# A change to a kernel

A Trainium2 kernel in Tile for eight cores. Each change is traced through the code before it is run; then its result is given, and at the end why.

## The inputs

From the reference program:

~~~python
kernel_name = 'mk_recurrent_d2_jaxref_r8_69b37c'
~~~

The reference program's inputs, by name, type and shape, before any split over the cores:

~~~text
L0_attn_x: bfloat16 [8, 512, 128]
L0_attn_Wq: bfloat16 [128, 128]
L0_attn_bq: bfloat16 [128]
L0_attn_Wk: bfloat16 [128, 128]
L0_attn_bk: bfloat16 [128]
L0_attn_Wv: bfloat16 [128, 128]
L0_attn_bv: bfloat16 [128]
L0_ffn_gate: bfloat16 [128, 8]
L0_ffn_W1: bfloat16 [8, 128, 256]
L0_ffn_b1: bfloat16 [8, 256]
L0_ffn_W2: bfloat16 [8, 256, 128]
L0_ffn_b2: bfloat16 [8, 128]
L1_attn_norm_w: bfloat16 [128]
L1_attn_in_proj_w: bfloat16 [512, 128]
L1_attn_conv_w: bfloat16 [256, 4]
L1_attn_conv_b: bfloat16 [256]
L1_attn_x_proj_w: bfloat16 [40, 256]
L1_attn_dt_proj_w: bfloat16 [256, 8]
L1_attn_dt_proj_b: bfloat16 [256]
L1_attn_A_log: bfloat16 [256, 16]
L1_attn_D: bfloat16 [256]
L1_attn_out_proj_w: bfloat16 [128, 256]
L1_ffn_centroids: bfloat16 [8, 128]
L1_ffn_gamma: bfloat16 [8, 128]
L1_ffn_beta: bfloat16 [8, 128]
L1_ffn_W1: bfloat16 [8, 512, 128]
L1_ffn_b1: bfloat16 [8, 512]
L1_ffn_W2: bfloat16 [8, 128, 512]
L1_ffn_b2: bfloat16 [8, 128]
~~~

## The kernel

This version passes the check below. Lines that stand in the diff are not repeated here, as marked.

~~~python
import concourse.bass as bass
from concourse import mybir
from concourse.masks import make_identity
from contextlib import ExitStack
F32 = mybir.dt.float32
BF = mybir.dt.bfloat16
HF = mybir.dt.float16
AF = mybir.ActivationFunctionType
OP = mybir.AluOpType
AX = mybir.AxisListType
EPS = 1e-5
NEG = -1.0e30
T, D, TB = 512, 128, 4
E0, H0 = 8, 256
E1, F1 = 8, 512
DI, NS = 256, 16
def input_shard_spec():
    return {"L0_attn_x": (("core_a", "core_b", "hbm"), None, None)}
def kernel(tc, ins, outs):
    nc = tc.nc
    V, S, G, PE, SP = nc.vector, nc.scalar, nc.gpsimd, nc.tensor, nc.sync
    out = outs[0]
    with ExitStack() as ctx:
        cst = ctx.enter_context(tc.tile_pool(name="cst", bufs=1))
# ... lines 25 to 36 stand in the diff
        def con(shape, dt, name):
# ... lines 38 to 55 stand in the diff
            t = con([128, n], BF, name)
            eng.memset(t[:], 0.0)
            return t
# ... lines 59 to 114 stand in the diff
                V.bn_stats(st[:, k, :], src[:, t, :])
            for k, t in enumerate(tbs):
# ... lines 117 to 160 stand in the diff
            lg = sb([128, TB, 8], F32, "lg")
            V.tensor_tensor(lg[:], plg[:, 32:40].unsqueeze(1).to_broadcast([128, TB, 8]), b3(mv0[:, :, 0]), op=OP.mult)
            V.tensor_tensor(lg[:], plg[:, 0:32].rearrange("p (t e) -> p t e", e=8), lg[:], op=OP.subtract)
            m1 = sb([128, TB], F32, "m1")
            V.tensor_reduce(m1[:], lg[:], axis=AX.X, op=OP.max)
            dl = sb([128, TB, 8], F32, "dl")
            V.tensor_tensor(dl[:], lg[:], b3(m1[:]), op=OP.subtract)
            V.tensor_tensor(dl[:], dl[:], b3(r0[:]), op=OP.mult)
            ex0 = sb([128, TB, 8], F32, "ex0")
            S.activation(ex0[:], dl[:], AF.Exp)
            eq = sb([128, TB, 8], F32, "eq")
            V.tensor_scalar(eq[:], dl[:], 0.0, NEG, op0=OP.is_ge, op1=OP.mult)
            V.tensor_tensor(eq[:], eq[:], dl[:], op=OP.add)
            m2 = sb([128, TB], F32, "m2")
            V.tensor_reduce(m2[:], eq[:], axis=AX.X, op=OP.max)
            mk = sb([128, TB, 8], F32, "mk")
            V.tensor_tensor(mk[:], dl[:], b3(m2[:]), op=OP.is_ge)
            yield
            V.tensor_tensor(mk[:], mk[:], ex0[:], op=OP.mult)
            ssum = sb([128, TB], F32, "ssum")
            V.tensor_reduce(ssum[:], mk[:], axis=AX.X, op=OP.add)
            zsum = sb([128, TB], F32, "zsum")
            V.tensor_reduce(zsum[:], ex0[:], axis=AX.X, op=OP.add)
            V.scalar_tensor_tensor(ssum[:], zsum[:], 1e-12, ssum[:], op0=OP.mult, op1=OP.max)
            V.reciprocal(ssum[:], ssum[:])
            V.tensor_tensor(wgt[:], mk[:], b3(ssum[:]), op=OP.mult)
            V.tensor_copy(wgp[:, :, 0:8], wgt[:])
            yield
# ... lines 189 to 318 stand in the diff
        for i in range(2):
            for k in range(4):
                G.tensor_scalar(cdg[:, i, k, :], idb[:], cw32[:, i, k:k + 1], 1.0, op0=OP.mult, op1=OP.mult)
        ddg = con([128, 2, 128], HF, "ddg")
        for i in range(2):
            G.tensor_scalar(ddg[:, i, :], idb[:], vcol[:, 19 + i:20 + i], 0.5, op0=OP.mult, op1=OP.mult)
        cvw = con([128, 2, 4, 128], HF, "cvw")
        zw, wot = con([128, 2, 128], HF, "zw"), con([128, 2, 128], HF, "wot")
        xpt = con([128, 2, 128], HF, "xpt")
        dtpt = con([128, DI], BF, "dtpt")
        cgt = con([128, 24], F32, "cgt")
        centh = con([128, 8], BF, "centh")
        wdt = con([128, 2, DI], HF, "wdt")
        dtpp = con([128, 2, 128], BF, "dtpp")
        G.memset(dtpp[:], 0.0)
        G.tensor_copy(dtpp[:, :, 0:8], dtp[:])
        xpz = con([128, DI], BF, "xpz")
        G.memset(xpz[:], 0.0)
        G.tensor_copy(xpz[0:8, :], xpn[0:8, :])
        G.memset(xpt[:], 0.0)
        def prep1():
            for i in range(2):
                p = ps("pcw")
                mm(p[:], winp[:, i, :], cdg[:, i, :, :].rearrange("p k d -> p (k d)"))
                S.mul(cvw[:, i, :, :].rearrange("p k d -> p (k d)"), p[:], vcol[:, 16:17])
        def prep2():
            p = ps("pzw")
            for i in range(2):
                mm(p[:, i * 128:(i + 1) * 128], winp[:, 2 + i, :], idb[:])
                mm(p[:, 256 + i * 128:384 + i * 128], wout[:, i * 128:(i + 1) * 128], idb[:])
            S.mul(zw[:].rearrange("p i d -> p (i d)"), p[:, 0:256], vcol[:, 16:17])
            S.mul(wot[:].rearrange("p i d -> p (i d)"), p[:, 256:512], 0.5)
            p = ps("pxp")
            for i in range(2):
                mm(p[:, i * 128:(i + 1) * 128], xpn[:, i * 128:(i + 1) * 128], idb[:])
                mm(p[:, 256 + i * 128:384 + i * 128], dtpp[:, i, :], idb[:])
            S.copy(dtpt[:], p[:, 256:512])
            S.mul(xpt[:, :, 0:40], p[:, 0:256].rearrange("p (i d) -> p i d", d=128)[:, :, 0:40], 0.5)
        def prep3():
            p = ps("pwd")
# ... lines 359 to 387 stand in the diff
        G.memset(bet8[:], 0.0)
# ... lines 389 to 396 stand in the diff
                mm(p[:], cvw[:, i, k, :], hnt[:, 1 + k:1 + k + T], k == 0, False)
            mm(p[:], cbr[:, i * 128:(i + 1) * 128], ones[:], False, True)
# ... lines 399 to 415 stand in the diff
        pdt, cls = [], []
        for i in range(2):
            p = ps("pdt")
            for j in range(2):
                mm(p[:], wdt[:, j, i * 128:(i + 1) * 128], xi[:, j, :], j == 0, j == 1)
            pdt.append(p)
        pc = ps("pc")
        for i in range(2):
            mm(pc[:], xpt[:, i, :], xi[:, i, :], i == 0, i == 1)
        pbt = ps("pbt")
        for t in range(TB):
            for i in range(2):
                mm(pbt[:, t * 16:(t + 1) * 16], xi[:, i, t * 128:(t + 1) * 128], xpt[:, i, 8:24], i == 0, i == 1)
        for i in range(2):
            cl = rot.tile([128, T], F32, name="cl", tag="th")
            V.tensor_scalar(cl[:], pdt[i][:], vcol[:, 17 + i:18 + i], 40.0, op0=OP.add, op1=OP.min)
            S.activation(cl[:], cl[:], AF.Exp)
            S.activation(cl[:], cl[:], AF.Ln, bias=1.0)
            cls.append(cl)
            if i == 0:
                csb = sb([128, T], HF, "csb")
                S.copy(csb[0:40, :], pc[0:40, :])
                cdr = nc.dram_tensor("cdr", [NS, T], HF)
                SP.dma_start(out=cdr[:, :], in_=csb[24:40, :])
                crep = sb([128, NS, T], HF, "crep")
                for q in range(8):
# ... lines 442 to 447 stand in the diff
        bd = sb([128, 8, TB, 128, 2], HF, "bd", "big")
        def mk_bd(sp):
            V.tensor_tensor(bd[:, sp, :, :, :], id2[:].unsqueeze(1).to_broadcast([128, TB, 128, 2]),
                            bt[:, :, 2 * sp:2 * sp + 2].unsqueeze(2).to_broadcast([128, TB, 128, 2]), op=OP.mult)
        def delta(i):
            V.scalar_tensor_tensor(dlt[:, i, :], pdt[i][:], vcol[:, 17 + i:18 + i], cls[i][:], op0=OP.add, op1=OP.max)
            V.scalar_tensor_tensor(du[:, i, :], dlt[:, i, :], 0.5, xi[:, i, :], op0=OP.mult, op1=OP.mult)
            p2 = ps("pdu")
            for t in range(TB):
                mm(p2[:, t * 128:(t + 1) * 128], du[:, i, t * 128:(t + 1) * 128], idh[:])
            S.copy(dut[:, :, i * 128:(i + 1) * 128], p2[:].rearrange("p (t d) -> p t d", d=128))
        mk_bd(0)
        delta(0)
        mk_bd(1)
        delta(1)
# ... lines 463 to 494 stand in the diff
            V.tensor_reduce(mx[:], sc, axis=AX.X, op=OP.max)
            V.tensor_tensor(ohp[:, :, 0:8], sc, b3(mx[:]), op=OP.is_ge)
            yield
            p = ps("poh")
            for t in range(TB):
                mm(p[:, t * 128:(t + 1) * 128], ohp[:, t, :], idh[:])
            oht = sb([128, T], HF, "oht")
            S.copy(oht[:].rearrange("p (c b) -> p b c", b=TB), p[:].rearrange("p (b c) -> p b c", b=TB))
            mdr = nc.dram_tensor("mdr", [E1, T], HF)
            SP.dma_start(out=mdr[:, :], in_=oht[0:8, :])
# ... lines 505 to 513 stand in the diff
            V.tensor_scalar(al[:], al[:], 1.0, None, op0=OP.add)
            V.reciprocal(al[:], al[:])
            am = sb([128, TB, 8], F32, "am")
            V.tensor_tensor(am[:], ohp[:, :, 0:8], b3(al[:]), op=OP.mult)
            V.tensor_copy(amp[:, :, 0:8], am[:])
            yield
            p = ps("pam")
            for t in range(TB):
                mm(p[:, t * 128:(t + 1) * 128], amp[:, t, :], idh[:])
            amT = sb([128, T], HF, "amT")
            S.copy(amT[:], p[:])
            yield
            p = ps("pb1")
            for e in range(E1):
                mm(p[:], bet8[:, e, :], w11t[:, 0, e * F1:(e + 1) * F1], e == 0, False)
            mm(p[:], idb[:], b11[:], False, True)
            S.copy(b1f[:], p[:])
            yield
            xm = sb([128, E1, T], HF, "xm")
            for e in range(E1):
                V.tensor_tensor(xm[:, e, :], hnt[:, 4:T + 4], mrep[:, e, :], op=OP.mult)
                yield
            a1 = sb([128, 4, T], HF, "a1")
            for f in range(4):
                p = ps("pu1")
                for e in range(E1):
                    mm(p[:], w11g[:, e, f * 128:(f + 1) * 128], xm[:, e, :], e == 0, False)
                    if e == 3:
                        yield
                mm(p[:], b1f[:, f * 128:(f + 1) * 128], oht[:], False, True)
                S.activation(a1[:, f, :], p[:], AF.Relu)
                yield
            acc = ps("pffn", "acc")
            a1r = a1[:].rearrange("p f (c b) -> p f b c", b=TB)
            pend = []
            def flush():
                while pend:
                    t, hf, yw = pend.pop(0)
                    sl = slice(t * 128, (t + 1) * 128)
                    for e4 in range(4):
                        mm(acc[:, sl], idh[:], yw[:, e4, :], False, hf == 1 and e4 == 3)
            for t in range(TB):
                sl = slice(t * 128, (t + 1) * 128)
                mm(acc[:, sl], amT[:, sl], b21[:], t == 0, False)
                mm(acc[:, sl], idh[:], xn1[:, t, :], False, False)
                for hf in range(2):
                    p = ps("py1")
                    for f in range(4):
                        mm(p[:], a1r[:, f, t, :], w21t[:, f, hf * 512:(hf + 1) * 512], f == 0, f == 3)
                    flush()
                    yw = rot.tile([128, 4, 128], HF, name="yw")
                    for e4 in range(4):
                        S.mul(yw[:, e4, :], p[:, e4 * 128:(e4 + 1) * 128], am[:, t, hf * 4 + e4:hf * 4 + e4 + 1])
                    pend.append((t, hf, yw))
                    yield
            flush()
            yield
            c40 = con([128, 1], F32, "c40")
            G.memset(c40[:], 40.0)
            sg = sb([128, T], F32, "sg")
            S.activation(sg[:], acc[:], AF.Relu, bias=c40[:])
            S.activation(sg[:], sg[:], AF.Exp, scale=-1.0, bias=c40[:])
            yield
            S.activation(sg[:], sg[:], AF.Ln, bias=1.0)
            S.activation(sg[:], sg[:], AF.Exp, scale=-1.0)
            yield
            g1 = sb([128, T], F32, "g1")
            V.tensor_tensor(g1[:], acc[:], sg[:], op=OP.mult)
# ... lines 582 to 589 stand in the diff
        pbs, das, hs, hcs = {}, {}, {}, {}
        py = {}
        def stage_b(u):
            i, s = divmod(u, NS)
            da = rot.tile([128, T], F32, name="da", bufs=5)
            S.activation(da[:], dlt[:, i, :], AF.Exp, scale=nega[:, i, s:s + 1])
            pb = ps("pb", "pb")
            for t in range(TB):
                mm(pb[:, t * 128:(t + 1) * 128], dut[:, t, i * 128:(i + 1) * 128], bd[:, s // 2, t, :, s % 2])
# ... lines 599 to 607 stand in the diff
            (V if u in DVE_C else G).tensor_tensor(hc[:], h[:], crep[:, s, :], op=OP.mult)
            hcs[u] = hc
# ... lines 610 to 615 stand in the diff
        stage_b(1)
        po = None
        for u in range(N + LAG):
            if u < N:
                stage_s(u)
                if u % 2 == 0 and u // 2 + 2 < 8:
                    mk_bd(u // 2 + 2)
            if u + 2 < N:
                stage_b(u + 2)
            if u - LAG >= 0:
                stage_y(u - LAG)
                if u - LAG == NS - 1:
                    V.tensor_tensor(yz[:, 0, :], py[0][:], zs[:, 0, :], op=OP.mult)
            if u >= 1:
                next(bg, None)
            if 8 <= u:
                next(bg, None)
        for _ in bg:
            pass
        V.tensor_tensor(yz[:, 1, :], py[1][:], zs[:, 1, :], op=OP.mult)
        po = ps("po", "acc")
# ... lines 637 to 643 stand in the diff
        mine = sb([128, T], BF, "mine")
        for k in range(2):
            cs = slice(k * 256, (k + 1) * 256)
            V.tensor_tensor(x2[:, cs], po[:, cs], M["g1"][:, cs], op=OP.mult)
            V.tensor_tensor(mine[:, cs], x2[:, cs], x1f[:, cs], op=OP.add)
        every = sb([128, 8, T], BF, "every")
        with tc.collective(replica_groups=[list(range(8))], shared_outs=[every[:]], sems=1) as cc:
            (recv,) = cc.sems
            cc.remote_dma_broadcast_einops(every[:], mine[:], remote_sem=recv, repeat="R p f -> S p R f")
            cc.wait_inc(recv, 16, acquire=[every[:]])
        SP.dma_start(out=out[:, :, :].rearrange("r (p t) d -> p r (t d)", t=TB), in_=every[:])
~~~

## The check

Each version is built for the chip and then run in the instruction-level simulator with its race detector on. The run must end, and the outputs must be finite and agree with the reference within bounds. A version can fail by a data race, a semaphore race, a deadlock, NaN or inf, wrong values, a read of memory that it has not written, or a refusal by the build. The simulator fills memory that was never written with NaN and refuses most reads of bytes that still belong to an earlier tile. Tile gives a tile its slot at its first write; tiles of one tag take their slots in the order in which the code first writes them, while other ready work may be reordered; a deadlock over slots is found when the kernel is built.

## Change 1, to the kernel above

~~~diff
--- before.py
+++ after.py
@@ -25,12 +25,12 @@
         wk = ctx.enter_context(tc.tile_pool(name="wk", bufs=1))
         rot = ctx.enter_context(tc.tile_pool(name="rot", bufs=4))
         pp = ctx.enter_context(tc.tile_pool(name="pp", bufs=1, space=bass.MemoryType.PSUM))
-        flip = [0]
+        flip, solo = [0], [False]
         def ps(name, tag=None, shape=(128, 512), dt=F32):
             if tag is None:
                 flip[0] += 1
-                tag = ("pa", "pa", "pa", "pb", "pb")[flip[0] % 5]
-            bufs = {"pa": 3, "pb": 2, "acc": 3}[tag]
+                tag = "pa" if solo[0] or flip[0] % 2 else "pb"
+            bufs = {"pa": 3, "pb": 3, "acc": 2}[tag]
             return pp.tile(list(shape), dt, name=name, tag=tag, bufs=bufs)
         def sb(shape, dt, name, tag=None):
             return wk.tile(shape, dt, name=name, tag=tag or name)
@@ -38,18 +38,8 @@
             return cst.tile(shape, dt, name=name)
         def mm(o, a, b, start=True, stop=True):
             PE.matmul(o, lhsT=a, rhs=b, start=start, stop=stop, skip_group_check=True)
+        ctx.enter_context(tc.manual_schedule())
         S.preload_act_table_set("exp_and_others")
-        xb = sb([128, TB, D], BF, "xb")
-        SP.dma_start(out=xb[:], in_=ins["L0_attn_x"][0, :, :].rearrange("(p tb) d -> p tb d", tb=TB))
-        gateb, wq, wkk, wv = con([128, E0], BF, "gateb"), con([128, 128], BF, "wq"), con([128, 128], BF, "wkk"), con([128, 128], BF, "wv")
-        bqc = con([128, 1], BF, "bqc")
-        S.dma_start(out=gateb[:], in_=ins["L0_ffn_gate"][:, :])
-        S.dma_start(out=wq[:], in_=ins["L0_attn_Wq"][:, :])
-        S.dma_start(out=wkk[:], in_=ins["L0_attn_Wk"][:, :])
-        S.dma_start(out=wv[:], in_=ins["L0_attn_Wv"][:, :])
-        w10 = con([128, E0, H0], BF, "w10")
-        for q in range(2):
-            SP.dma_start(out=w10[:, q * 4:q * 4 + 4, :], in_=ins["L0_ffn_W1"][q * 4:q * 4 + 4, :, :].rearrange("e d h -> d e h"))
         wrm = con([128, T], BF, "wrm")
         V.memset(wrm[:], 0.0)
         def zpad(n, name, eng=V):
@@ -59,56 +49,66 @@
         vecs = zpad(128, "vecs")
         b20 = zpad(128, "b20")
         bvr = zpad(128, "bvr")
-        S.dma_start(out=bqc[:], in_=ins["L0_attn_bq"][:].rearrange("(h o) -> h o", o=1))
-        S.dma_start(out=vecs[0:16, :], in_=ins["L0_ffn_b1"][:, :].rearrange("e (j h) -> (e j) h", h=128))
-        ones = con([128, T], BF, "ones")
-        V.memset(ones[:], 1.0)
         idb = con([128, 128], BF, "idb")
         make_identity(nc, idb[:])
+        cgb = zpad(128, "cgb")
+        xpn = zpad(DI, "xpn")
+        cbr = zpad(DI, "cbr")
+        b11 = zpad(F1, "b11")
+        b21 = zpad(128, "b21")
+        nhalf = con([128, 4], F32, "nhalf")
+        V.memset(nhalf[:], -0.5)
+        xb = sb([128, TB, D], BF, "xb")
+        gateb, wq, wkk, wv = con([128, E0], BF, "gateb"), con([128, 128], BF, "wq"), con([128, 128], BF, "wkk"), con([128, 128], BF, "wv")
+        bqc = con([128, 1], BF, "bqc")
+        w10 = con([128, E0, H0], BF, "w10")
+        w20 = con([128, E0, 2, 128], BF, "w20")
+        winp = con([128, 4, 128], BF, "winp")
+        cwb = con([128, 2, 4], BF, "cwb")
+        wout = con([128, DI], BF, "wout")
+        dtp = con([128, 2, 8], BF, "dtp")
+        alog = con([128, 2, NS], BF, "alog")
+        w11t = con([128, 1, E1 * F1], BF, "w11t")
+        w21t = con([128, 4, E1 * 128], BF, "w21t")
+        SP.dma_start(out=xb[:], in_=ins["L0_attn_x"][0, :, :].rearrange("(p tb) d -> p tb d", tb=TB))
+        S.dma_start(out=gateb[:], in_=ins["L0_ffn_gate"][:, :])
+        SP.dma_start(out=wkk[:], in_=ins["L0_attn_Wk"][:, :])
+        S.dma_start(out=wq[:], in_=ins["L0_attn_Wq"][:, :])
+        S.dma_start(out=bqc[:], in_=ins["L0_attn_bq"][:].rearrange("(h o) -> h o", o=1))
+        S.dma_start(out=wv[:], in_=ins["L0_attn_Wv"][:, :])
+        G.dma_start(out=vecs[0:16, :], in_=ins["L0_ffn_b1"][:, :].rearrange("e (j h) -> (e j) h", h=128))
         G.dma_start(out=vecs[16:17, :], in_=ins["L1_attn_norm_w"][:].rearrange("(o h) -> o h", o=1))
         G.dma_start(out=vecs[17:19, :], in_=ins["L1_attn_dt_proj_b"][:].rearrange("(o h) -> o h", o=2))
         G.dma_start(out=vecs[19:21, :], in_=ins["L1_attn_D"][:].rearrange("(o h) -> o h", o=2))
-        G.dma_start(out=bvr[0:1, :], in_=ins["L0_attn_bv"][:].rearrange("(o h) -> o h", o=1))
-        G.dma_start(out=b20[0:8, :], in_=ins["L0_ffn_b2"][:, :])
-        w20 = con([128, E0, 2, 128], BF, "w20")
-        SP.dma_start(out=w20[:], in_=ins["L0_ffn_W2"][:, :, :].rearrange("e (j h) d -> h e j d", h=128))
-        winp = con([128, 4, 128], BF, "winp")
-        SP.dma_start(out=winp[:], in_=ins["L1_attn_in_proj_w"][:, :].rearrange("(i e) d -> e i d", e=128))
-        cwb = con([128, 2, 4], BF, "cwb")
+        for q in range(2):
+            SP.dma_start(out=w10[:, q * 4:q * 4 + 4, :], in_=ins["L0_ffn_W1"][q * 4:q * 4 + 4, :, :].rearrange("e d h -> d e h"))
+        ones = con([128, T], BF, "ones")
+        V.memset(ones[:], 1.0)
+        SP.dma_start(out=bvr[0:1, :], in_=ins["L0_attn_bv"][:].rearrange("(o h) -> o h", o=1))
         SP.dma_start(out=cwb[:], in_=ins["L1_attn_conv_w"][:, :].rearrange("(i e) k -> e i k", e=128))
-        wout = con([128, DI], BF, "wout")
-        SP.dma_start(out=wout[:], in_=ins["L1_attn_out_proj_w"][:, :])
-        dtp = con([128, 2, 8], BF, "dtp")
-        SP.dma_start(out=dtp[:], in_=ins["L1_attn_dt_proj_w"][:, :].rearrange("(i e) k -> e i k", e=128))
-        alog = con([128, 2, NS], BF, "alog")
-        SP.dma_start(out=alog[:], in_=ins["L1_attn_A_log"][:, :].rearrange("(i e) k -> e i k", e=128))
-        xpn = zpad(DI, "xpn", G)
-        cbr = zpad(DI, "cbr", G)
-        cgb = zpad(128, "cgb", G)
-        b11 = zpad(F1, "b11", G)
-        b21 = zpad(128, "b21", G)
-        SP.dma_start(out=xpn[0:40, :], in_=ins["L1_attn_x_proj_w"][:, :])
-        SP.dma_start(out=cbr[0:1, :], in_=ins["L1_attn_conv_b"][:].rearrange("(o h) -> o h", o=1))
         SP.dma_start(out=cgb[0:8, :], in_=ins["L1_ffn_centroids"][:, :])
         SP.dma_start(out=cgb[8:16, :], in_=ins["L1_ffn_gamma"][:, :])
         SP.dma_start(out=cgb[16:24, :], in_=ins["L1_ffn_beta"][:, :])
+        SP.dma_start(out=xpn[0:40, :], in_=ins["L1_attn_x_proj_w"][:, :])
+        SP.dma_start(out=winp[:], in_=ins["L1_attn_in_proj_w"][:, :].rearrange("(i e) d -> e i d", e=128))
+        SP.dma_start(out=dtp[:], in_=ins["L1_attn_dt_proj_w"][:, :].rearrange("(i e) k -> e i k", e=128))
+        SP.dma_start(out=b20[0:8, :], in_=ins["L0_ffn_b2"][:, :])
+        for q in range(2):
+            SP.dma_start(out=w20[:, q * 4:q * 4 + 4, :, :], in_=ins["L0_ffn_W2"][q * 4:q * 4 + 4, :, :].rearrange("e (j h) d -> h e j d", h=128))
+        SP.dma_start(out=wout[:], in_=ins["L1_attn_out_proj_w"][:, :])
+        SP.dma_start(out=alog[:], in_=ins["L1_attn_A_log"][:, :].rearrange("(i e) k -> e i k", e=128))
+        SP.dma_start(out=cbr[0:1, :], in_=ins["L1_attn_conv_b"][:].rearrange("(o h) -> o h", o=1))
         SP.dma_start(out=b11[0:8, :], in_=ins["L1_ffn_b1"][:, :])
         SP.dma_start(out=b21[0:8, :], in_=ins["L1_ffn_b2"][:, :])
-        w11t = con([128, 1, E1 * F1], BF, "w11t")
         SP.dma_start_transpose(out=w11t[:], in_=ins["L1_ffn_W1"][:, :, :].rearrange("e f d -> (e f) d"))
-        w21t = con([128, 4, E1 * 128], BF, "w21t")
         SP.dma_start_transpose(out=w21t[:], in_=ins["L1_ffn_W2"][:, :, :].rearrange("e d f -> (e d) f"))
         idh = con([128, 128], HF, "idh")
         G.tensor_copy(idh[:], idb[:])
-        negi = con([128, 128], BF, "negi")
-        G.tensor_scalar(negi[:], idb[:], NEG, 1.0, op0=OP.mult, op1=OP.mult)
-        id2 = con([128, 128, 2], HF, "id2")
-        G.tensor_copy(id2[:], idb[:].unsqueeze(2).to_broadcast([128, 128, 2]))
         def warm(n, N=512):
             p = ps("pwarm", "acc")
             for _ in range(n):
                 mm(p[:, 0:N], wrm[:, 0:128], wrm[:, 0:N])
-        warm(6)
+        warm(5)
         def stats(dst, src, nm, tbs):
             st = sb([128, len(tbs), 6], F32, nm + "st%d" % tbs[0])
             for k, t in enumerate(tbs):
@@ -117,44 +117,47 @@
                 V.bn_aggr(dst[:, t, :], st[:, k, :])
         mv0 = sb([128, TB, 2], F32, "mv0")
         stats(mv0, xb, "l0", range(TB))
-        nhalf = con([128, 4], F32, "nhalf")
-        V.memset(nhalf[:], -0.5)
         r0 = sb([128, TB], F32, "r0")
         ve0 = sb([128, TB], F32, "ve0")
         V.tensor_scalar(ve0[:], mv0[:, :, 1], EPS, None, op0=OP.add)
         G.tensor_tensor(r0[:], ve0[:], nhalf[:], op=OP.pow)
+        negi = con([128, 128], BF, "negi")
+        G.tensor_scalar(negi[:], idb[:], NEG, 1.0, op0=OP.mult, op1=OP.mult)
+        id2 = con([128, 128, 2], HF, "id2")
+        G.tensor_copy(id2[:], idb[:].unsqueeze(2).to_broadcast([128, 128, 2]))
         pxr = ps("pxr")
         for t in range(TB):
             mm(pxr[:, t * 128:(t + 1) * 128], xb[:, t, :], idb[:])
         xtr = sb([128, T], BF, "xtr")
         S.copy(xtr[:], pxr[:])
+        xn = sb([128, TB, D], HF, "xn")
+        for t in range(TB):
+            V.tensor_scalar(xn[:, t, :], xb[:, t, :], mv0[:, t, 0:1], r0[:, t:t + 1], op0=OP.subtract, op1=OP.mult)
+        plg = ps("plg")
+        for t in range(TB):
+            mm(plg[:, t * 8:t * 8 + 8], xtr[:, t * 128:(t + 1) * 128], gateb[:])
+        mm(plg[:, 32:40], ones[:, 0:128], gateb[:])
         pm = ps("pm")
         mm(pm[:, 0:128], wq[:], wkk[:])
         mm(pm[:, 128:129], wkk[:], bqc[:])
-        mm(pm[:, 256:384], wv[:], idb[:])
-        mm(pm[:, 384:512], vecs[:], idb[:])
         mqk = con([128, 128], HF, "mqk")
         S.mul(mqk[:], pm[:, 0:128], 1.0 / 128)
         ccol = con([128, 1], F32, "ccol")
         S.mul(ccol[:], pm[:, 128:129], 1.0 / 128)
-        plg = ps("plg")
-        for t in range(TB):
-            mm(plg[:, t * 8:t * 8 + 8], xtr[:, t * 128:(t + 1) * 128], gateb[:])
-        mm(plg[:, 32:40], ones[:, 0:128], gateb[:])
-        warm(4)
-        xn = sb([128, TB, D], HF, "xn")
-        for t in range(TB):
-            V.tensor_scalar(xn[:, t, :], xb[:, t, :], mv0[:, t, 0:1], r0[:, t:t + 1], op0=OP.subtract, op1=OP.mult)
+        warm(2)
         pxt = ps("pxt")
         for t in range(TB):
             mm(pxt[:, t * 128:(t + 1) * 128], xn[:, t, :], idh[:])
         xnt = sb([128, T], HF, "xnt")
         S.copy(xnt[:, 0:256], pxt[:, 0:256])
         V.tensor_copy(xnt[:, 256:512], pxt[:, 256:512])
+        pm2 = ps("pm2")
+        mm(pm2[:, 256:384], wv[:], idb[:])
+        mm(pm2[:, 384:512], vecs[:], idb[:])
         vcol = con([128, 24], F32, "vcol")
-        V.tensor_copy(vcol[:], pm[:, 384:408])
+        V.tensor_copy(vcol[:], pm2[:, 384:408])
         wvt = con([128, 128], HF, "wvt")
-        V.tensor_copy(wvt[:], pm[:, 256:384])
+        S.copy(wvt[:], pm2[:, 256:384])
         def b3(a):
             return a.unsqueeze(2).to_broadcast([128, TB, 8])
         def gating():
@@ -189,130 +192,10 @@
         wgt = sb([128, TB, 8], F32, "wgt")
         wgp = sb([128, TB, 128], HF, "wgp")
         G.memset(wgp[:], 0.0)
-        a0 = sb([128, E0, 2, T], HF, "a0", "big")
-        l1n = [0]
-        def l1(n, dve=()):
-            for _ in range(n):
-                k = l1n[0]
-                l1n[0] += 1
-                e, j = k // 2, k % 2
-                p = ps("pu0")
-                mm(p[:], w10[:, e, j * 128:(j + 1) * 128], xnt[:])
-                bcol = vcol[:, k:k + 1]
-                if k in dve:
-                    V.tensor_scalar(a0[:, e, j, :], p[:], bcol, 0.0, op0=OP.add, op1=OP.max)
-                else:
-                    S.activation(a0[:, e, j, :], p[:], AF.Relu, bias=bcol)
-        pg = ps("pg")
-        mm(pg[:], mqk[:], xnt[:])
-        gT = sb([128, T], HF, "gT")
-        S.activation(gT[:], pg[:], AF.Identity, bias=ccol[:])
-        gt = gating()
-        next(gt)
-        l1(2)
-        nmx = sb([128, TB], BF, "nmx")
-        for lb in range(TB):
-            sl = slice(lb * 128, (lb + 1) * 128)
-            p = ps("psc")
-            mm(p[:], gT[:, sl], xnt[:], True, False)
-            mm(p[:, sl], idb[:], negi[:], False, True)
-            V.tensor_reduce(nmx[:, lb:lb + 1], p[:], axis=AX.X, op=OP.max, negate=True)
-        pvv = ps("pvv")
-        for t in range(TB):
-            sl = slice(t * 128, (t + 1) * 128)
-            mm(pvv[:, sl], xnt[:, sl], wvt[:], True, False)
-            mm(pvv[:, sl], ones[:, 0:128], bvr[:], False, True)
-        v1 = sb([128, TB, 129], HF, "v1")
-        G.memset(v1[:, :, 128:129], 1.0)
-        S.copy(v1[:, :, 0:128], pvv[:].rearrange("p (t d) -> p t d", d=128))
-        l1(3)
-        next(gt)
-        pt = sb([128, TB, T], HF, "pt")
-        for mb in range(TB):
-            sl = slice(mb * 128, (mb + 1) * 128)
-            p = ps("pst")
-            mm(p[:], xnt[:, sl], gT[:], True, False)
-            mm(p[:, sl], idb[:], negi[:], False, False)
-            for lb in range(TB):
-                mm(p[:, lb * 128:(lb + 1) * 128], nmx[:, lb:lb + 1].to_broadcast([128, 128]), idb[:], False, lb == TB - 1)
-            S.activation(pt[:, mb, :], p[:], AF.Exp)
-            l1(2, (6, 8, 10, 12))
-        l1(3, (13, 15))
-        pwt = ps("pwt")
-        for t in range(TB):
-            mm(pwt[:, t * 128:(t + 1) * 128], wgp[:, t, :], idh[:])
-        wgT = sb([128, T], HF, "wgT")
-        S.copy(wgT[:], pwt[:])
-        rs = sb([128, TB], F32, "rs")
-        att = sb([128, TB, D], F32, "att")
-        for k in range(2):
-            pk = ps("patt")
-            for q in range(2):
-                lb = 2 * k + q
-                for mb in range(TB):
-                    mm(pk[:, q * 129:(q + 1) * 129], pt[:, mb, lb * 128:(lb + 1) * 128], v1[:, mb, :], mb == 0, mb == TB - 1)
-            pv3 = pk[:, 0:258].rearrange("p (t d) -> p t d", d=129)
-            V.reciprocal(rs[:, 2 * k:2 * k + 2], pv3[:, :, 128])
-            for q in range(2):
-                lb = 2 * k + q
-                V.tensor_scalar(att[:, lb, :], pv3[:, q, 0:128], rs[:, lb:lb + 1], 0.5, op0=OP.mult, op1=OP.mult)
-        pmoe = ps("pmoe", "acc")
-        x1 = sb([128, TB, D], F32, "x1")
-        xf = sb([128, TB, D], F32, "xf")
-        G.tensor_copy(xf[:], xb[:])
-        mv1 = sb([128, TB, 2], F32, "mv1")
-        va = sb([128, TB], F32, "va")
-        rr = sb([128, TB], F32, "rr")
-        hn = sb([128, TB, D], HF, "hn")
-        hnt = sb([128, T + 4], HF, "hnt")
-        G.memset(hnt[:, 0:4], 0.0)
-        hl = sb([128, TB, D], HF, "hl")
-        hlt = sb([128, T], HF, "hlt")
-        hnr = hnt[:, 4:T + 4].rearrange("p (c b) -> p b c", b=TB)
-        hlr = hlt[:].rearrange("p (c b) -> p b c", b=TB)
-        th0 = sb([128, T], F32, "th0")
-        pend = []
-        def acc_flush():
-            while pend:
-                t, hf, yw = pend.pop(0)
-                sl = slice(t * 128, (t + 1) * 128)
-                for e4 in range(4):
-                    mm(pmoe[:, sl], idh[:], yw[:, e4, :], False, hf == 1 and e4 == 3)
-        def moe0_tb(t):
-            sl = slice(t * 128, (t + 1) * 128)
-            mm(pmoe[:, sl], wgT[:, sl], b20[:], t == 0, False)
-            for hf in range(2):
-                p = ps("py0")
-                for e4 in range(4):
-                    e = hf * 4 + e4
-                    for j in range(2):
-                        mm(p[:, e4 * 128:(e4 + 1) * 128], a0[:, e, j, sl], w20[:, e, j, :], j == 0, j == 1)
-                acc_flush()
-                yw = rot.tile([128, 4, 128], HF, name="yw")
-                V.tensor_tensor(yw[:], p[:].rearrange("p (e d) -> p e d", d=128),
-                                wgt[:, t, hf * 4:hf * 4 + 4].unsqueeze(2).to_broadcast([128, 4, 128]), op=OP.mult)
-                pend.append((t, hf, yw))
-        def x1_half(k):
-            cs = slice(k * 256, (k + 1) * 256)
-            ts = slice(2 * k, 2 * k + 2)
-            S.activation(th0[:, cs], pmoe[:, cs], AF.Tanh, scale=0.5)
-            xv = x1[:, ts, :].rearrange("p t d -> p (t d)")
-            V.scalar_tensor_tensor(xv, th0[:, cs], 1.0, pmoe[:, cs], op0=OP.add, op1=OP.mult)
-            V.tensor_tensor(xv, xv, att[:, ts, :].rearrange("p t d -> p (t d)"), op=OP.mult)
-            V.tensor_tensor(xv, xv, xf[:, ts, :].rearrange("p t d -> p (t d)"), op=OP.add)
-            stats(mv1, x1, "l1", [2 * k, 2 * k + 1])
-            V.tensor_scalar(va[:, ts], mv1[:, ts, 1], 1.0 + EPS, EPS * EPS, op0=OP.mult, op1=OP.add)
-            G.tensor_tensor(rr[:, ts], va[:, ts], nhalf[:, ts], op=OP.pow)
-        def hn_half(k):
-            for t in (2 * k, 2 * k + 1):
-                V.tensor_scalar(hn[:, t, :], x1[:, t, :], mv1[:, t, 0:1], rr[:, t:t + 1], op0=OP.subtract, op1=OP.mult)
-        pht = [None]
-        def ht_half(k):
-            if k == 0:
-                pht[0] = ps("pht")
-            for t in (2 * k, 2 * k + 1):
-                mm(pht[0][:, t * 128:(t + 1) * 128], hn[:, t, :], idh[:])
-            S.copy(hnr[:, 2 * k:2 * k + 2, :], pht[0][:, k * 256:(k + 1) * 256].rearrange("p (b c) -> p b c", b=2))
+        ohp = sb([128, TB, 128], HF, "ohp")
+        amp = sb([128, TB, 128], HF, "amp")
+        G.memset(ohp[:], 0.0)
+        G.memset(amp[:], 0.0)
         cdg = con([128, 2, 4, 128], BF, "cdg")
         cw32 = con([128, 2, 4], F32, "cw32")
         G.tensor_copy(cw32[:], cwb[:])
@@ -359,29 +242,48 @@
             for i in range(2):
                 mm(p[:, i * 256:(i + 1) * 256], xpz[:, i * 128:(i + 1) * 128], dtpt[:])
             S.mul(wdt[:].rearrange("p i d -> p (i d)"), p[:], 0.5)
+        def prep0():
             p = ps("pcg")
             mm(p[:, 0:128], cgb[:], idb[:])
-            S.copy(cgt[:], p[:, 0:24])
+            V.tensor_copy(cgt[:], p[:, 0:24])
         nega = con([128, 2, NS], F32, "nega")
-        moe0_tb(0)
-        prep1()
-        moe0_tb(1)
-        acc_flush()
-        prep2()
-        moe0_tb(2)
-        x1_half(0)
-        prep3()
-        moe0_tb(3)
-        acc_flush()
-        S.activation(nega[:], alog[:], AF.Exp)
-        G.tensor_scalar(nega[:], nega[:], -1.0, 1.0, op0=OP.mult, op1=OP.mult)
-        hn_half(0)
-        ht_half(0)
-        warm(2)
-        x1_half(1)
-        hn_half(1)
-        warm(6)
-        ht_half(1)
+        a0 = sb([128, E0, 2, T], HF, "a0", "big")
+        l1n = [0]
+        def l1(n, dve=()):
+            for _ in range(n):
+                k = l1n[0]
+                l1n[0] += 1
+                e, j = k // 2, k % 2
+                p = ps("pu0")
+                mm(p[:], w10[:, e, j * 128:(j + 1) * 128], xnt[:])
+                bcol = vcol[:, k:k + 1]
+                if k in dve:
+                    V.tensor_scalar(a0[:, e, j, :], p[:], bcol, 0.0, op0=OP.add, op1=OP.max)
+                else:
+                    S.activation(a0[:, e, j, :], p[:], AF.Relu, bias=bcol)
+        pg = ps("pg")
+        mm(pg[:], mqk[:], xnt[:])
+        gT = sb([128, T], HF, "gT")
+        S.activation(gT[:], pg[:], AF.Identity, bias=ccol[:])
+        gt = gating()
+        next(gt)
+        l1(2)
+        nmx = sb([128, TB], BF, "nmx")
+        for lb in range(TB):
+            sl = slice(lb * 128, (lb + 1) * 128)
+            p = ps("psc")
+            mm(p[:], gT[:, sl], xnt[:], True, False)
+            mm(p[:, sl], idb[:], negi[:], False, True)
+            V.tensor_reduce(nmx[:, lb:lb + 1], p[:], axis=AX.X, op=OP.max, negate=True)
+        pvv = ps("pvv")
+        for t in range(TB):
+            sl = slice(t * 128, (t + 1) * 128)
+            mm(pvv[:, sl], xnt[:, sl], wvt[:], True, False)
+            mm(pvv[:, sl], ones[:, 0:128], bvr[:], False, True)
+        v1 = sb([128, TB, 129], HF, "v1")
+        G.memset(v1[:, :, 128:129], 1.0)
+        S.copy(v1[:, :, 0:128], pvv[:].rearrange("p (t d) -> p t d", d=128))
+        prep0()
         G.tensor_copy(centh[:], cgt[:, 0:8])
         w11g = con([128, E1, F1], HF, "w11g")
         bet8 = con([128, E1, 128], BF, "bet8")
@@ -389,8 +291,122 @@
         for e in range(E1):
             G.tensor_copy(bet8[:, e, e:e + 1], cgt[:, 16 + e:17 + e])
         b1f = con([128, F1], HF, "b1f")
+        for e in range(E1):
+            G.tensor_scalar(w11g[:, e, :], w11t[:, 0, e * F1:(e + 1) * F1], cgt[:, 8 + e:9 + e], 1.0, op0=OP.mult, op1=OP.mult)
+        l1(3)
+        next(gt)
+        pt = sb([128, TB, T], HF, "pt")
+        for mb in range(TB):
+            sl = slice(mb * 128, (mb + 1) * 128)
+            p = ps("pst")
+            mm(p[:], xnt[:, sl], gT[:], True, False)
+            mm(p[:, sl], idb[:], negi[:], False, False)
+            for lb in range(TB):
+                mm(p[:, lb * 128:(lb + 1) * 128], nmx[:, lb:lb + 1].to_broadcast([128, 128]), idb[:], False, lb == TB - 1)
+            S.activation(pt[:, mb, :], p[:], AF.Exp)
+            l1(2, (6, 8, 10, 12))
+        l1(3, (13, 15))
+        pwt = ps("pwt")
+        for t in range(TB):
+            mm(pwt[:, t * 128:(t + 1) * 128], wgp[:, t, :], idh[:])
+        wgT = sb([128, T], HF, "wgT")
+        S.copy(wgT[:], pwt[:])
+        rs = sb([128, TB], F32, "rs")
+        att = sb([128, TB, D], F32, "att")
+        for k in range(2):
+            pk = ps("patt")
+            for q in range(2):
+                lb = 2 * k + q
+                for mb in range(TB):
+                    mm(pk[:, q * 129:(q + 1) * 129], pt[:, mb, lb * 128:(lb + 1) * 128], v1[:, mb, :], mb == 0, mb == TB - 1)
+            pv3 = pk[:, 0:258].rearrange("p (t d) -> p t d", d=129)
+            V.reciprocal(rs[:, 2 * k:2 * k + 2], pv3[:, :, 128])
+            for q in range(2):
+                lb = 2 * k + q
+                V.tensor_scalar(att[:, lb, :], pv3[:, q, 0:128], rs[:, lb:lb + 1], 0.5, op0=OP.mult, op1=OP.mult)
+        pmoe = ps("pmoe", "acc")
+        x1 = sb([128, TB, D], F32, "x1")
+        mv1 = sb([128, TB, 2], F32, "mv1")
+        va = sb([128, TB], F32, "va")
+        rr = sb([128, TB], F32, "rr")
+        hn = sb([128, TB, D], HF, "hn")
+        hnt = sb([128, T + 4], HF, "hnt")
+        G.memset(hnt[:, 0:4], 0.0)
+        hnr = hnt[:, 4:T + 4].rearrange("p (c b) -> p b c", b=TB)
+        th0 = sb([128, T], F32, "th0")
+        pend = []
+        def acc_flush(keep=0):
+            while len(pend) > keep:
+                t, hf, yw = pend.pop(0)
+                sl = slice(t * 128, (t + 1) * 128)
+                for e4 in range(4):
+                    mm(pmoe[:, sl], idh[:], yw[:, e4, :], False, hf == 1 and e4 == 3)
+        def moe0_tb(t):
+            sl = slice(t * 128, (t + 1) * 128)
+            mm(pmoe[:, sl], wgT[:, sl], b20[:], t == 0, False)
+            for hf in range(2):
+                p = ps("py0")
+                for e4 in range(4):
+                    e = hf * 4 + e4
+                    for j in range(2):
+                        mm(p[:, e4 * 128:(e4 + 1) * 128], a0[:, e, j, sl], w20[:, e, j, :], j == 0, j == 1)
+                acc_flush(1)
+                yw = rot.tile([128, 4, 128], HF, name="yw")
+                V.tensor_tensor(yw[:], p[:].rearrange("p (e d) -> p e d", d=128),
+                                wgt[:, t, hf * 4:hf * 4 + 4].unsqueeze(2).to_broadcast([128, 4, 128]), op=OP.mult)
+                pend.append((t, hf, yw))
+        def x1_half(k):
+            if k == 0:
+                acc_flush(2)
+            else:
+                acc_flush()
+            cs = slice(k * 256, (k + 1) * 256)
+            ts = slice(2 * k, 2 * k + 2)
+            S.activation(th0[:, cs], pmoe[:, cs], AF.Tanh, scale=0.5)
+            xv = x1[:, ts, :].rearrange("p t d -> p (t d)")
+            V.scalar_tensor_tensor(xv, th0[:, cs], 1.0, pmoe[:, cs], op0=OP.add, op1=OP.mult)
+            V.tensor_tensor(xv, xv, att[:, ts, :].rearrange("p t d -> p (t d)"), op=OP.mult)
+            V.tensor_tensor(xv, xv, xb[:, ts, :].rearrange("p t d -> p (t d)"), op=OP.add)
+            stats(mv1, x1, "l1", [2 * k, 2 * k + 1])
+            V.tensor_scalar(va[:, ts], mv1[:, ts, 1], 1.0 + EPS, EPS * EPS, op0=OP.mult, op1=OP.add)
+            G.tensor_tensor(rr[:, ts], va[:, ts], nhalf[:, ts], op=OP.pow)
+        def hn_half(k):
+            for t in (2 * k, 2 * k + 1):
+                V.tensor_scalar(hn[:, t, :], x1[:, t, :], mv1[:, t, 0:1], rr[:, t:t + 1], op0=OP.subtract, op1=OP.mult)
+        pht = [None]
+        def ht_half(k):
+            if k == 0:
+                pht[0] = ps("pht")
+            for t in (2 * k, 2 * k + 1):
+                mm(pht[0][:, t * 128:(t + 1) * 128], hn[:, t, :], idh[:])
+            S.copy(hnr[:, 2 * k:2 * k + 2, :], pht[0][:, k * 256:(k + 1) * 256].rearrange("p (b c) -> p b c", b=2))
+        moe0_tb(0)
+        moe0_tb(1)
+        prep1()
+        moe0_tb(2)
+        x1_half(0)
+        moe0_tb(3)
+        hn_half(0)
+        acc_flush()
+        ht_half(0)
+        x1_half(1)
+        prep2()
+        prep3()
+        S.activation(nega[:], alog[:], AF.Exp)
+        V.tensor_scalar(nega[:], nega[:], -1.0, None, op0=OP.mult)
+        hn_half(1)
+        warm(4)
+        ht_half(1)
         xi = sb([128, 2, T], HF, "xi")
         zs = sb([128, 2, T], HF, "zs")
+        zth, zsb, pz = [], [], []
+        for i in range(2):
+            p = ps("pz")
+            mm(p[:], zw[:, i, :], hnt[:, 4:T + 4])
+            a = sb([128, T], HF, "zth%d" % i)
+            S.activation(a[:], p[:], AF.Tanh, scale=0.5)
+            zth.append(a)
+            pz.append(p)
         for i in range(2):
             p = ps("pxi")
             for k in range(4):
@@ -399,17 +415,11 @@
             th = rot.tile([128, T], F32, name="th")
             S.activation(th[:], p[:], AF.Tanh, scale=0.5)
             V.scalar_tensor_tensor(xi[:, i, :], th[:], 1.0, p[:], op0=OP.add, op1=OP.mult)
-        zth, zsb = [], []
-        for i in range(2):
-            p = ps("pz")
-            mm(p[:], zw[:, i, :], hnt[:, 4:T + 4])
-            a = sb([128, T], HF, "zth%d" % i)
+        S.preload_act_table_set("natural_log_exp_and_others")
+        for i in range(2):
             b = sb([128, T], HF, "zsb%d" % i)
-            S.activation(a[:], p[:], AF.Tanh, scale=0.5)
-            S.copy(b[:], p[:])
-            zth.append(a)
+            S.copy(b[:], pz[i][:])
             zsb.append(b)
-        S.preload_act_table_set("natural_log_exp_and_others")
         dlt = sb([128, 2, T], F32, "dlt")
         du = sb([128, 2, T], HF, "du")
         dut = sb([128, TB, DI], HF, "dut")
@@ -442,6 +452,15 @@
                     SP.dma_start(out=crep[:, q * 2:(q + 1) * 2, :], in_=cdr[q * 2:(q + 1) * 2, :].partition_broadcast(128))
         bt = sb([128, TB, NS], HF, "bt")
         V.tensor_copy(bt[:].rearrange("p t s -> p (t s)"), pbt[:, 0:64])
+        ve1 = sb([128, TB], F32, "ve1")
+        rho = sb([128, TB], F32, "rho")
+        G.tensor_scalar(ve1[:], mv1[:, :, 1], EPS, 1.0, op0=OP.add, op1=OP.mult)
+        G.tensor_tensor(rho[:], ve1[:], nhalf[:], op=OP.pow)
+        G.tensor_tensor(rho[:], rho[:], va[:], op=OP.mult)
+        G.tensor_tensor(rho[:], rho[:], rr[:], op=OP.mult)
+        xn1 = sb([128, TB, D], HF, "xn1")
+        for t in range(TB):
+            G.tensor_scalar(xn1[:, t, :], hn[:, t, :], rho[:, t:t + 1], 1.0, op0=OP.mult, op1=OP.mult)
         for i in range(2):
             G.tensor_tensor(zs[:, i, :], zth[i][:], zsb[i][:], op=OP.mult)
             G.tensor_tensor(zs[:, i, :], zs[:, i, :], zsb[i][:], op=OP.add)
@@ -463,32 +482,9 @@
         x1f = x1[:].rearrange("p t d -> p (t d)")
         M = {}
         def moe1():
-            hl32 = sb([128, TB, D], F32, "hl32")
-            for t in range(TB):
-                G.tensor_scalar(hl32[:, t, :], x1[:, t, :], mv1[:, t, 0:1], rr[:, t:t + 1], op0=OP.subtract, op1=OP.mult)
-            G.tensor_tensor(hl[:], hl32[:], hn[:], op=OP.subtract)
-            ve1 = sb([128, TB], F32, "ve1")
-            r1 = sb([128, TB], F32, "r1")
-            G.tensor_scalar(ve1[:], mv1[:, :, 1], EPS, 1.0, op0=OP.add, op1=OP.mult)
-            G.tensor_tensor(r1[:], ve1[:], nhalf[:], op=OP.pow)
-            xn1 = sb([128, TB, D], HF, "xn1")
-            for t in range(TB):
-                G.tensor_scalar(xn1[:, t, :], x1[:, t, :], mv1[:, t, 0:1], r1[:, t:t + 1], op0=OP.subtract, op1=OP.mult)
-            M["xn1"] = xn1
-            ohp = sb([128, TB, 128], HF, "ohp")
-            amp = sb([128, TB, 128], HF, "amp")
-            G.memset(ohp[:], 0.0)
-            G.memset(amp[:], 0.0)
-            yield
-            p = ps("phl")
-            for t in range(TB):
-                mm(p[:, t * 128:(t + 1) * 128], hl[:, t, :], idh[:])
-            S.copy(hlr[:, :, :], p[:].rearrange("p (b c) -> p b c", b=TB))
-            yield
             psc = ps("psc1")
             for t in range(TB):
-                mm(psc[:, t * 8:t * 8 + 8], hnr[:, t, :], centh[:], True, False)
-                mm(psc[:, t * 8:t * 8 + 8], hlr[:, t, :], centh[:], False, True)
+                mm(psc[:, t * 8:t * 8 + 8], hnr[:, t, :], centh[:])
             sc = psc[:, 0:32].rearrange("p (t e) -> p t e", e=8)
             yield
             mx = sb([128, TB], F32, "mx")
@@ -505,9 +501,7 @@
             mrep = sb([128, E1, T], HF, "mrep")
             SP.dma_start(out=mrep[:], in_=mdr[:, :].partition_broadcast(128))
             al = sb([128, TB], F32, "al")
-            V.tensor_tensor(al[:], va[:], rr[:], op=OP.mult)
-            V.tensor_tensor(al[:], al[:], r1[:], op=OP.mult)
-            V.tensor_tensor(al[:], al[:], mx[:], op=OP.mult)
+            V.tensor_tensor(al[:], rho[:], mx[:], op=OP.mult)
             V.tensor_scalar(al[:], al[:], -1.0, 80.0, op0=OP.mult, op1=OP.min)
             S.activation(al[:], al[:], AF.Exp)
             yield
@@ -582,8 +576,7 @@
             M["g1"] = g1
             yield
         bg = moe1()
-        for e in range(E1):
-            G.tensor_scalar(w11g[:, e, :], w11t[:, 0, e * F1:(e + 1) * F1], cgt[:, 8 + e:9 + e], 1.0, op0=OP.mult, op1=OP.mult)
+        solo[0] = True
         yz = sb([128, 2, T], HF, "yz")
         DVE_C = (7, 15, 23, 29, 31)
         N = 2 * NS
@@ -599,9 +592,6 @@
             das[u], pbs[u] = da, pb
         def stage_s(u):
             i, s = divmod(u, NS)
-            if s == 0:
-                py[i] = ps("py", "acc")
-                mm(py[i][:], ddg[:, i, :], xi[:, i, :], True, False)
             h = rot.tile([128, T], HF, name="h", bufs=8)
             V.tensor_tensor_scan(h[:], das.pop(u)[:], pbs.pop(u)[:], 0.0, op0=OP.mult, op1=OP.add)
             hc = rot.tile([128, T], HF, name="hc", bufs=5)
@@ -610,6 +600,9 @@
         yz_done = {}
         def stage_y(u):
             i, s = divmod(u, NS)
+            if s == 0:
+                py[i] = ps("py", "acc")
+                mm(py[i][:], ddg[:, i, :], xi[:, i, :], True, False)
             mm(py[i][:], idh[:], hcs.pop(u)[:], False, s == NS - 1)
         LAG = 3
         stage_b(0)
@@ -637,7 +630,7 @@
         yzr = yz[:].rearrange("p i (c b) -> p i b c", b=TB)
         for t in range(TB):
             sl = slice(t * 128, (t + 1) * 128)
-            mm(po[:, sl], idh[:], M["xn1"][:, t, :], True, False)
+            mm(po[:, sl], idh[:], xn1[:, t, :], True, False)
             for i in range(2):
                 mm(po[:, sl], yzr[:, i, t, :], wot[:, i, :], False, i == 1)
         x2 = sb([128, T], F32, "x2")
~~~

### Trace

1. Hunks in order.
 - `ps`: untagged tiles alternate between `pa` and `pb`, or all take `pa` once `solo[0]` is set. Slots become `pa` 3, `pb` 3, `acc` 2.
 - `tc.manual_schedule()` is entered, and the loads are reordered across SP, S and G. `w20` is loaded in two halves. The `zpad` memsets move to V.
 - `negi`, `id2`, `xn`, `plg` and `pm` move. A new PSUM tile `pm2` takes the wv and vecs products. Warm counts change.
 - `ohp`, `amp` and their memsets leave `moe1`. The `cdg` to `prep3` block moves above the attention. `prep0` is split off.
 - `w11g` is scaled earlier. `xf`, `hl`, `hlt` and `hl32` go. `acc_flush(keep)` is added.
 - `pz` tiles come before `pxi`, and the table preload moves.
 - `rho` and `xn1` are built outside `moe1`, and the scores lose the `hlr` term.
 - The `py[i]` allocation moves from `stage_s` to `stage_y`.

2. PSUM capacity. A `[128, 512]` F32 tile is 2 KiB per partition, one bank. 3+3+2 = 8 banks, exactly what exists.

3. Slots in the front part. Flip counts: `pxr` 1 (pa), `plg` 2 (pb), `pm` 3 (pa), `pxt` 4 (pb), `pm2` 5 (pa), `pg` 6 (pb). `plg` is held longest, until `next(gt)`. Does anything on `pb` need its slot before then? `plg`, `pxt` and `pg` fill three slots, and the fourth `pb` tile is in `l1(2)`, written after `next(gt)`. `pxt` has also been copied by then. This closes.

4. Middle part. `psc`, `pvv`, `pcg`, `pst`, `pu0`, `pwt`, `patt` and `py0` each have their reader written right after them. `pht` is held from `ht_half(0)` to `ht_half(1)`, while `pzw`, `pxp` and `pwd` pass. One held tile plus short ones fits three slots even if two fall on its tag.

5. The longer-held group: with X and Y as the two tags, `pz0` X, `pz1` Y, `pxi0` X, `pxi1` Y, `pdt0` X, `pdt1` Y, `pc` X, `pbt` Y, `pdu0` X, `pdu1` Y. `pdt0` is the third X. `pc` is the fourth X and needs `pz0` or `pxi0`: `S.copy(b[:], pz[i][:])` and the `xi` product both stand before it. `pdu0` wants a further X, when `pxi0` and `pz0` are both finished. No cycle.

6. The scan part. `solo[0] = True` comes before `stage_b(0)`, so the untagged tiles of `moe1` take only `pa` and `stage_b` takes `pb`. At iteration u, `stage_s(u)` consumes tile u before `stage_b(u + 2)` writes one, so two are live of three. `moe1` keeps at most one long tile (`psc1`, or `pu1` over its inner yield) plus its successor, within three.

7. `acc` has only two slots: can `pffn`, `py[0]`, `py[1]` and `po` block each other? `py[0]` is first written in `stage_y(0)` at u=3. Its last read is the `yz[:, 0, :]` product at u=18. `py[1]` is first written at u=19, so only one `py` is live beside `pffn`. `po` comes after `for _ in bg` and the `yz[:, 1, :]` product, so both slots have been released by then. Had `py[1]` stayed in `stage_s(16)` at u=16, two `py` tiles plus `pffn` could have met; the move avoids that. Earlier, `pmoe` and a `pwarm` share the two slots, and `pwarm` has no readers.

8. `acc_flush(keep)`. `moe0_tb(0)` leaves two entries pending. Each later half flushes to one, then appends, giving two. After `moe0_tb(2)` the list is (2,0),(2,1). `x1_half(0)` calls `acc_flush(2)`, which flushes nothing; it reads columns 0:256, t=0 and 1, whose eight groups of matmuls are already written. Closed. At the end `acc_flush()` empties (3,0) and (3,1) before `x1_half(1)`. `yw` has 4 slots in `rot` with at most two pending.
 Flags: only t=0's `b20` matmul has start; it clears the bank's bits. The first write at t=1..3 then overwrites, as the Trainium skill's PSUM page states for bits left clear, and each comes before its own flushes.

9. `py[i]` in `stage_y`: `ddg` with start True is written before the first `hc` matmul, and stop is at s=15. `hc` has 5 slots: at u, tiles u-3..u are live, four. `da` has three live of 5.

10. Moved reads. `cdg` reads `cwb` and `ddg` reads `vcol`, both written above. `vcol` reads only `pm2[:, 384:408]` and `wvt` reads 256:384, both produced. `prep0` writes `cgt` through V before `centh`, `bet8` and `w11g` read it on G, so G touches no PSUM. `w11g` needs the transposed `w11t`; G waits for that DMA, but the DMA sits on SP and depends on nothing G does later. `ohp` and `amp` are zeroed before `moe1` fills columns 0:8. `xn1`, `rho` and `hnr` are enclosing names not assigned in the generator; `M` is read only for `g1`.

11. `w20` halves: the destination `w20[:, q * 4:q * 4 + 4, :, :]` matches e 0..3 and 4..7, covering all eight. `zpad` memsets on V stand before the DMAs that fill rows. The two transposes share one stream, SP, so the crossbar hazard of the Trainium skill's DMA page does not arise.

12. `big`: `a0` is 8·2·512·2 = 16 KiB and `bd` is 8·4·128·2·2 = 16 KiB. `mk_bd(0)` comes after the last `moe0_tb`. SBUF use falls with `xf`, `hl32`, `hl` and `hlt` gone.

13. Activation tables. Tanh, Exp, Relu and copies precede `preload_act_table_set("natural_log_exp_and_others")`; all Tanh calls now stand before it, and Ln only after. The skill's ScalarE page puts exp and tanh in the first set, exp and ln in the second. `nega` is negated on V, with no hazard.

14. Algebra. `rho` = r1·va·rr, with rr = va^-0.5. `hn·rho` = (x1−m)·rr²·va·r1 = (x1−m)·r1, the old `xn1`. `al` = rho·mx equals the old va·rr·r1·mx. `xb` in F32 addition replaces its F32 copy exactly.

15. Precision. Scores now use fp16 `hn` alone. Its rounding, near 2.4e-4 relative per element, gives a score error around 1e-4 to 2e-4 of the score spread. A top-1 choice flips only when the top two lie that close: perhaps one token in 4096. `x1` already carries fp16 errors from the attention and MoE parts, so near-ties were already exposed. Whether one flipped row breaks the bound is not printed; it is the main numeric risk.

16. Manual order needs every reader to follow its writer in the text. `mk_bd(u//2+2)` at even u precedes the `stage_b` that needs it: sp=2 is written at u=0 and read by `stage_b(4)` at u=2. The second `next(gt)` writes `wgp` before `pwt`. `crep` and `mrep` DMAs follow their stores as before. How the builder treats the collective under a manual schedule is not shown.

17. Weighing. No slot cycle, unwritten read or illegal operand was found. The riskiest new access is `py[1]` taking one of two `acc` banks beside `pffn`; it closes through the `yz[:, 0, :]` read at u=18, before `stage_y(16)` at u=19. The remaining doubt is the dropped low part of the routing scores. The forecast is a pass.

Verdict before the run: it passes the check (chance of passing: 77 in 100).

### Result

The version passed the check.

## Why change 1 passed

A near version deadlocked:

~~~text
concourse.bass_interp.DeadlockException: Deadlock detected!
Tile py_1116 (needed by I-1117, InstMatmult from kernel.py::40) is waiting for a slot of tag 'acc' of pool 'pp' (bufs=2); all of that tag's slots are held by pffn_1103, py_807.
If the tiles on a line above must be live at the same time, raise bufs= for their tag or give some of them another tag.
Core 0, ins I-1125, InstMatmult from kernel.py::40 deadlocked waiting for instruction I-1117, InstMatmult from kernel.py::40 to start in instruction I-1125
Core 0, ins I-1126, InstMatmult from kernel.py::40 deadlocked waiting for instruction I-1125, InstMatmult from kernel.py::40 to start in instruction I-1126
[cut]
~~~

From that version to this one:

~~~diff
--- before.py
+++ after.py
@@ -593,7 +593,4 @@
         def stage_s(u):
             i, s = divmod(u, NS)
-            if s == 0:
-                py[i] = ps("py", "acc")
-                mm(py[i][:], ddg[:, i, :], xi[:, i, :], True, False)
             h = rot.tile([128, T], HF, name="h", bufs=8)
             V.tensor_tensor_scan(h[:], das.pop(u)[:], pbs.pop(u)[:], 0.0, op0=OP.mult, op1=OP.add)
@@ -604,4 +601,7 @@
         def stage_y(u):
             i, s = divmod(u, NS)
+            if s == 0:
+                py[i] = ps("py", "acc")
+                mm(py[i][:], ddg[:, i, :], xi[:, i, :], True, False)
             mm(py[i][:], idh[:], hcs.pop(u)[:], False, s == NS - 1)
         LAG = 3
~~~

The likeliest place to break is tag `acc`, cut to two slots by `bufs = {"pa": 3, "pb": 3, "acc": 2}[tag]`. `moe1` reaches `acc = ps("pffn", "acc")` on its 23rd `next`: 22 yields precede it, and the loop has made 7 + 16 calls by the end of u=15. `pffn` is last read by the `g1` product at u=21.

`py[0]` is still needed until `V.tensor_tensor(yz[:, 0, :], py[0][:], zs[:, 0, :], op=OP.mult)` at u=18. In the near version `stage_s(16)` asked for `py[1]` at u=16. Its message has `py_1116` waiting while `pffn_1103, py_807` hold both slots; they are likely `py[1]`, `pffn` and `py[0]`.

The matmuls that finish `py[0]`, in `stage_y(13)` to `stage_y(15)`, are written after that first write. Likely I-1117 is the `ddg` matmul, with I-1125 and I-1126 stuck behind it on the same engine.

Here `if s == 0:` stands in `stage_y`, so `py[1]` is first written at u=19, after the read at u=18. `po` comes after the reads of `py[1]` and `pffn`. The deciding rule, from the message and the settled slot rule, is that a tile waits at its first write until a slot is free, and that under `tc.manual_schedule()` this write holds up what is written after it on its engine.

On a chip. No chip run of this version is shown, and a pass in the simulator leaves that open.

The trace in hindsight. Step 7 decided it, naming the three-tile meeting that the near version's message shows; it did not count that `pffn` opens at u=15.

Step 8, "eight groups of matmuls": t=0 and 1 with two halves give four flushed groups, sixteen matmuls, besides two `b20` matmuls.

Step 9, "three live of 5": in code order `stage_s(u)` reads `da` u before `stage_b(u + 2)` writes one, so two are live, as step 6 counts for `pb`.

Step 15's "one token in 4096" was a guess, and step 16 left open the collective under the manual schedule. The pass shows that the values stayed within bounds and that the collective ran, for this check's inputs only; it does not count flipped tokens.

To carry over. When a change cuts a PSUM tag's slots under `tc.manual_schedule()`, count the loop trip at which each tile of that tag is first written and last read, including tiles opened inside an interleaved generator, and check that no first write stands, on its engine, before work that has to run before its slot is freed.
